# A change to a kernel

A Trainium2 kernel in raw Bass. Each change is traced through the code before it is run; then its result is given, and at the end why.

## The inputs

From the reference program:

~~~python
kernel_name = 'mk_xattn_ffn_d4_seqx_r8_213d5e'
~~~

The reference program's inputs, by name, type and shape:

~~~text
x: float32 [32, 64, 128]
ctx_1024: float32 [32, 64, 128]
mask_SxS2_ff0: float32 [64, 64]
L0_xattn_Lx: float32 [16, 128, 64]
L0_xattn_Ly: float32 [16, 128, 64]
L0_xattn_Lo: float32 [1, 16, 1, 64]
L0_xattn_Tx: float32 [16, 128, 64]
L0_xattn_Ty: float32 [16, 128, 64]
L0_xattn_To0: float32 [1, 16, 1, 64]
L0_xattn_To1: float32 [1, 1, 128]
L0_ffn_Wqkv: float32 [6, 128, 3072]
L0_ffn_q_scale: float32 [6, 64]
L0_ffn_k_scale: float32 [6, 64]
L0_ffn_Wo: float32 [6, 1024, 128]
L0_ffn_ln_g: float32 [6, 128]
L0_ffn_ln_b: float32 [6, 128]
L0_ffn_W1: float32 [6, 128, 682]
L0_ffn_b1: float32 [6, 682]
L0_ffn_W2: float32 [6, 341, 128]
L0_ffn_b2: float32 [6, 128]
L1_xattn_w_q: float32 [128, 128]
L1_xattn_b_q: float32 [128]
L1_xattn_w_k: float32 [128, 128]
L1_xattn_b_k: float32 [128]
L1_xattn_w_v: float32 [128, 128]
L1_xattn_b_v: float32 [128]
L1_xattn_w_out: float32 [128, 128]
L1_xattn_b_out: float32 [128]
L1_ffn_weight: float8_e4m3fn [128, 128]
L1_ffn_weight_scale: float32 []
L1_ffn_bias: float32 [128]
L2_xattn_Wq: float32 [128, 128]
L2_xattn_Wk: float32 [128, 128]
L2_xattn_Wv: float32 [128, 128]
L2_xattn_Wo: float32 [128, 128]
L2_xattn_bo: float32 [128]
L2_ffn_Wfc_s: float32 [128, 512]
L2_ffn_bfc_s: float32 [512]
L2_ffn_Wproj_s: float32 [512, 128]
L2_ffn_bproj_s: float32 [128]
L2_ffn_Wr: float32 [128, 8]
L2_ffn_Wfc: float32 [8, 128, 512]
L2_ffn_bfc: float32 [8, 512]
L2_ffn_Wproj: float32 [8, 512, 128]
L2_ffn_bproj: float32 [8, 128]
L3_xattn_Wq: float32 [128, 128]
L3_xattn_bq: float32 [128]
L3_xattn_Wk: float32 [128, 128]
L3_xattn_bk: float32 [128]
L3_xattn_Wv: float32 [128, 128]
L3_xattn_bv: float32 [128]
L3_xattn_Wo: float32 [128, 128]
L3_xattn_bo: float32 [128]
L3_ffn_Wp: float32 [128, 128]
L3_ffn_sim_matrix: float32 [8, 128]
L3_ffn_temperature: float32 []
L3_ffn_W1: float32 [8, 128, 512]
L3_ffn_b1: float32 [8, 512]
L3_ffn_W2: float32 [8, 512, 128]
L3_ffn_b2: float32 [8, 128]
~~~

## The kernel

This version passes the check below. Parts that the changes do not touch are left out, as marked.

~~~python
from contextlib import ExitStack
import numpy as np
import concourse.bass as bass
from concourse import mybir
F32 = mybir.dt.float32
BF16 = mybir.dt.bfloat16
I32 = mybir.dt.int32
ALU = mybir.AluOpType
ACT = mybir.ActivationFunctionType
AX = mybir.AxisListType
P = 128
SEQ = 64
TILES = 16
HEADS, HD = 16, 64
PAIRS = HEADS // 2
DEPTH = 6
# ... lines 17 to 20 left out
PHANTOM = 2
class Names:
    pass
def build(nc, a, out):
    ctx = ExitStack()
    with ctx:
        def sb(name, shape, dt=F32):
            return ctx.enter_context(nc.sbuf_tensor(name, shape, dt))
        def pb(name, shape, dt=F32):
# ... lines 30 to 32 left out
        def sem(name, first=0):
            s = ctx.enter_context(nc.semaphore(name))
            if first:
                primed.append((s, first))
            return s
        k.x = sb("x_all", [P, TILES, P])
        k.y = sb("y_all", [P, TILES, P])
        k.ident = sb("ident", [P, P])
        k.shift = sb("shift", [P, P])
        k.ones = sb("ones", [1, P])
# ... lines 43 to 46 left out
        k.stats = sb("stats", [P, 2, 6])
        k.mv = sb("mv", [P, 2, 2])
        k.rstd = sb("rstd", [P, 2, 1])
        k.normed = sb("normed", [P, 2, P])
# ... lines 51 to 53 left out
        k.v2 = sb("v2", [P, 2, 2, 512])
        k.logit = sb("logit", [P, 2, HEADS, SEQ])
        k.prob = sb("prob", [P, 2, HEADS, SEQ])
        k.probT = sb("probT", [P, PAIRS, P])
        k.oT = sb("oT", [P, PAIRS, P])
        k.top = sb("top", [P, 2, HEADS])
        k.den = sb("den", [P, 2, HEADS])
        k.rden = sb("rden", [P, 2, HEADS])
        k.w0 = pb("w0", [P, 1024])
        k.w1 = pb("w1", [P, 1024])
        k.w2 = pb("w2", [P, 1024])
        k.pt = pb("pt", [P, 512])
        k.py = pb("py", [P, 512])
        k.m_fc = sb("m_fc", [P, 9, 512])
        k.a_ly, k.a_lx, k.a_tx, k.a_ty = (k.m_fc[:, 2 * i:2 * i + 2, :].rearrange("p a n -> p (a n)")
                                          for i in range(4))
        k.a_tx = k.a_tx.rearrange("p (a n) -> p a n", a=2)
        k.a_ty = k.a_ty.rearrange("p (h n) -> p h n", h=PAIRS)
        k.a_lo = sb("a_lo", [P, PAIRS])
        k.a_to0 = sb("a_to0", [P, PAIRS])
        k.a_to1 = sb("a_to1", [1, P])
        k.a_mask = sb("a_mask", [P, SEQ])
# ... lines 76 to 160 left out
        k.xT_psum = sem("xT_psum", PHANTOM)
# ... lines 162 to 164 left out
        k.v_psum = sem("v_psum", PHANTOM)
        k.qT_ready = sem("qT_ready", PHANTOM)
        k.kT_ready = sem("kT_ready", PHANTOM)
        k.v_ready = sem("v_ready", PHANTOM)
        k.s_psum = sem("s_psum", PHANTOM)
        k.masked = sem("masked", PHANTOM)
        k.top_ready = sem("top_ready", PHANTOM)
        k.shifted = sem("shifted", PHANTOM)
        k.exp_ready = sem("exp_ready", PHANTOM)
        k.den_ready = sem("den_ready", PHANTOM)
        k.rden_ready = sem("rden_ready", PHANTOM)
        k.prob_ready = sem("prob_ready", PHANTOM)
        k.pT_psum = sem("pT_psum", PHANTOM)
        k.pT_ready = sem("pT_ready", PHANTOM)
        k.o_psum = sem("o_psum", PHANTOM)
        k.oT_ready = sem("oT_ready", PHANTOM)
        k.y_psum = sem("y_psum", PHANTOM)
        k.updated = sem("updated", PHANTOM)
        k.ctx_loaded = [sem("ctx_even"), sem("ctx_odd")]
        k.norm = Names()
        k.norm.stat = sem("norm_stat", PHANTOM)
        k.norm.mv = sem("norm_mv", PHANTOM)
        k.norm.eps = sem("norm_eps", PHANTOM)
        k.norm.rstd = sem("norm_rstd", PHANTOM)
        k.norm.normed = sem("norm_normed", PHANTOM)
        k.all_stat = sem("all_stat")
        k.all_mv = sem("all_mv")
        k.all_eps = sem("all_eps")
        k.all_rstd = sem("all_rstd")
        k.all_normed = sem("all_normed")
# ... lines 195 to 202 stand in the diff
        k.k_squared = sem("k_squared", B)
        k.q_turned = sem("q_turned", B)
        k.k_turned = sem("k_turned", B)
        k.q_norm2 = sem("q_norm2", B)
        k.k_norm2 = sem("k_norm2", B)
        k.newton_step = sem("newton_step", NEWTON * B)
        k.q_added = sem("q_added", B)
        k.k_added = sem("k_added", B)
        k.q_final = sem("q_final", B)
        k.k_final = sem("k_final", B)
        k.qT_psum = sem("qT_psum", B)
        k.kT_psum = sem("kT_psum", B)
# ... lines 215 to 231 left out
        k.d.xT_psum = sem("small_xT_psum", PHANTOM)
# ... lines 233 to 235 left out
        k.d.v_psum = sem("small_v_psum", PHANTOM)
        k.d.q_ready = sem("small_q_ready", PHANTOM)
        k.d.k8_ready = sem("small_k8_ready", PHANTOM)
        k.d.v_ready = sem("small_v_ready", PHANTOM)
        k.d.s_psum = sem("small_s_psum", PHANTOM)
        k.d.top = sem("small_top", PHANTOM)
        k.d.shifted = sem("small_shifted", PHANTOM)
        k.d.exp = sem("small_exp", PHANTOM)
        k.d.den = sem("small_den", PHANTOM)
        k.d.rden = sem("small_rden", PHANTOM)
        k.d.pT_psum = sem("small_pT_psum", PHANTOM)
        k.d.pT_ready = sem("small_pT_ready", PHANTOM)
        k.d.o_psum = sem("small_o_psum", PHANTOM)
        k.d.rows = sem("small_rows", PHANTOM)
        k.d.o_turned = sem("small_o_turned", PHANTOM)
        k.d.oT_ready = sem("small_oT_ready", PHANTOM)
        k.d.y_psum = sem("small_y_psum", PHANTOM)
        k.d.updated = sem("small_updated", PHANTOM)
# ... lines 254 to 303 left out
        def _(sp):
            sync_program(nc, sp, k, a, out)
        @block.tensor
        def _(pe):
            tensor_program(nc, pe, k)
        @block.scalar
        def _(act):
            scalar_program(nc, act, k)
        @block.vector
        def _(dve):
            vector_program(nc, dve, k)
        @block.gpsimd
        def _(pool):
            for s, first in primed:
                pool.sem_inc(s, first)
            gpsimd_program(nc, pool, k)
def steps(eng, first, step):
    with eng.Fori(1, TILES - 2, 2) as t:
# ... lines 322 to 364 stand in the diff
    eng.wait_ge(k.consts, 5)
    eng.wait_ge(s, value)
def link(dve, k, instruction):
    k.links += 1
    instruction.then_inc(k.vector_link, 1)
    dve.wait_ge(k.vector_link, k.links)
def scores_tensor(pe, k, s):
    for h in range(PAIRS):
        for p in range(2):
            for b in range(2):
                r = slice(64 * p, 64 * p + 64)
                c = slice(64 * b, 64 * b + 64)
# ... lines 377 to 408 stand in the diff
        act.wait_ge(k.k_psum, T + 1)
# ... lines 410 to 449 stand in the diff
    pool.tensor_tensor(flat, flat, k.rden[:, s, :, None].broadcast_to([P, HEADS, SEQ]),
                       ALU.mult).then_inc(k.prob_ready, 1)
def stats_vector(dve, k, n, T, s, rows):
    dve.bn_stats(k.stats[:, s, :], rows).then_inc(n.stat, 1)
    wait_apart(dve, k, n.stat, T + 1)
    dve.bn_aggr(k.mv[:, s, :], k.stats[:, s, :]).then_inc(n.mv, 1)
def normalise_vector(dve, k, n, T, s, rows, to):
    dve.wait_ge(n.rstd, T + 1)
    return dve.tensor_scalar(to, rows, k.mv[:, s, 0:1], k.rstd[:, s, :], ALU.subtract, ALU.mult)
def rstd_gpsimd(pool, k, n, T, s):
    pool.wait_ge(n.mv, T + 1)
    pool.tensor_tensor(k.rstd[:, s, :], k.mv[:, s, 1:2], k.eps[:, 0:1], ALU.add).then_inc(n.eps, 1)
# ... lines 462 to 503 stand in the diff
    dve.wait_ge(k.all_stat, n * TILES)
    for t in range(TILES):
        agg = dve.bn_aggr(k.mv4[:, t, :], k.stats4[:, t, :])
    agg.then_inc(k.all_mv, 1)
    dve.wait_ge(k.all_rstd, n)
    for t in range(TILES):
        last = dve.tensor_scalar(k.y[:, t, :], k.x[:, t, :], k.mv4[:, t, 0:1], k.rstd4[:, t:t + 1],
                                 ALU.subtract, ALU.mult)
    last.then_inc(k.all_normed, 1)
def fresh_gpsimd(pool, k, n):
    pool.wait_ge(k.all_mv, n)
    pool.tensor_tensor(k.rstd4[:, :], k.mv4[:, :, 1], k.eps[:, 0:1].broadcast_to([P, TILES]),
                       ALU.add).then_inc(k.all_eps, 1)
    pool.wait_ge(k.all_eps, n)
    pool.tensor_tensor(k.rstd4[:, :], k.rstd4[:, :], k.power[:, 0:1].broadcast_to([P, TILES]),
                       ALU.pow).then_inc(k.all_rstd, 1)
BEHIND = 3
def local_steps(eng, first, step):
    def single(i):
        step(first + i, i % 2, i, [0 <= i + n < TILES for n in (2, 1, 0, -1, -2, -3)])
    every = [True] * 6
    for i in range(3):
        single(i)
    with eng.Fori(3, TILES - 4, 2) as t:
        step(first + t, 1, t, every)
        step(first + t + 1, 0, t + 1, every)
    for i in range(TILES - 3, TILES + BEHIND):
        single(i)
def local_tensor(pe, k, first):
    def step(T, s, t, has):
        _, after, this, before, before2, before3 = has
        if this:
            pe.wait_ge(k.half_shifted, T + 1)
            if before2:
                pe.wait_ge(k.qT_ready, T - 1)
# ... lines 539 to 611 left out
        if before:
            wait_apart(pe, k, k.kT_ready, T)
            pe.wait_ge(k.qT_ready, T)
# ... lines 615 to 620 left out
            for h in range(PAIRS):
                for p in range(2):
                    for b in range(2):
                        r = slice(64 * p, 64 * p + 64)
                        c = slice(64 * b, 64 * b + 64)
                        mm = pe.matmul(k.w1[c, 512 * p + 64 * h:512 * p + 64 * h + 64], k.qT[r, 1 - s, h, c],
                                       k.kT[r, 1 - s, h, c], start=False, stop=True, skip_group_check=True)
            mm.then_inc(k.s_psum, 1)
    def rows(pairs):
        for h in pairs:
            mm = pe.matmul(k.py[:, 0:P], k.oT[:, h, :], k.b_wo[:, h, :], start=(h == 0), stop=(h == PAIRS - 1))
        return mm
    def turn_y(T, s):
        pe.wait_ge(k.y_copied, T + 1)
        pe.wait_ge(k.half_shifted, T)
        pe.transpose(k.pt[:, 0:P], k.ytile[:, s, :], k.ident[:, :]).then_inc(k.xT_psum, 1)
# ... lines 637 to 639 left out
    local_steps(pe, first, step)
def local_scalar(act, k, first, qfirst):
    def copy_y(T, s, t):
        act.copy(k.ytile[:, s, :], tile(k.y, t)).then_inc(k.y_copied, 1)
    def shift(T, s):
        act.wait_ge(k.xT_psum, T + 1)
        act.copy(k.sT[0:64, s, :], k.pt[0:64, 0:P])
        act.copy(k.sT[64:P, s, :].rearrange("p (b n) -> p b n", b=2)[:, :, 1:SEQ],
                 k.pt[64:P, 0:P].rearrange("p (b n) -> p b n", b=2)[:, :, 0:SEQ - 1]).then_inc(k.half_shifted, 1)
# ... lines 649 to 658 stand in the diff
            act.activation(k.sq[:, 0, :, :], k.w0[:, :], ACT.Square).then_inc(k.q_squared, 1)
        if this:
            act.wait_ge(k.k_psum, T + 1)
            act.wait_ge(k.k_norm2, T)
            act.activation(k.sq[:, 1, :, :], k.w1[:, :], ACT.Square).then_inc(k.k_squared, 1)
        if before:
            act.wait_ge(k.v_psum, T)
            act.copy(k.v2[:, 1 - s, :, :], k.w2[:, :]).then_inc(k.v_ready, 1)
        if before:
            act.wait_ge(k.qT_psum, T)
            act.copy(k.qT[:, 1 - s, :, :], k.w0[:, :]).then_inc(k.qT_ready, 1)
        if before2:
            act.wait_ge(k.pT_psum, T - 1)
            act.copy(k.probT[:, :, :], k.w2[:, :]).then_inc(k.pT_ready, 1)
        if before:
            act.wait_ge(k.kT_psum, T)
            act.copy(k.kT[:, 1 - s, :, :], k.w1[:, :]).then_inc(k.kT_ready, 1)
        if after:
            shift(T + 1, 1 - s)
        if after2:
            copy_y(T + 2, s, t + 2)
        if before2:
            act.wait_ge(k.o_psum, T - 1)
            act.wait_ge(k.y_psum, T - 2)
            act.copy(k.oT[:, :, :], k.w2[:, :]).then_inc(k.oT_ready, 1)
# ... lines 684 to 690 left out
def local_vector(dve, k, first):
    def rotate(T, s, i, w, turned, squared, transposed, added):
        dve.wait_ge(squared, T + 1)
        dve.wait_ge(transposed, T - 1)
        heads = w[:, :].rearrange("p (h d) -> p h d", d=HD)
        dve.tensor_tensor(k.straights[s][:, i, :, :], heads,
                          k.rot[:, 2 * i, None, :].broadcast_to([P, HEADS, HD]), ALU.mult)
        dve.wait_ge(added, T)
        half = HD // 2
        for to, of in ((slice(0, half), slice(half, HD)), (slice(half, HD), slice(0, half))):
            last = dve.tensor_tensor(k.turned[:, i, :, to], heads[:, :, of],
                                     k.rot[:, 2 * i + 1, None, to].broadcast_to([P, HEADS, half]), ALU.mult)
        last.then_inc(turned, 1)
    def reciprocal_norms(T, s):
# ... lines 705 to 711 left out
        dve.tensor_scalar(r.bitcast(I32), m.bitcast(I32), -0.5, float(0x5f3759df), ALU.mult,
                          ALU.add).then_inc(k.newton_step, 1)
        for n in range(3):
            dve.wait_ge(k.newton_step, T * NEWTON + (2 + 3 * n))
            dve.tensor_tensor(u, r, r, ALU.mult).then_inc(k.newton_step, 1)
            dve.wait_ge(k.newton_step, T * NEWTON + (3 + 3 * n))
            dve.scalar_tensor_tensor(out=u, in0=u, scalar=-0.5, in1=m, op0=ALU.mult,
                                     op1=ALU.mult).then_inc(k.newton_step, 1)
            dve.wait_ge(k.newton_step, T * NEWTON + (4 + 3 * n))
            dve.scalar_tensor_tensor(out=r, in0=u, scalar=1.5, in1=r, op0=ALU.add,
                                     op1=ALU.mult).then_inc(k.newton_step, 1)
# ... lines 723 to 746 stand in the diff
            for i, norm2 in enumerate((k.q_norm2, k.k_norm2)):
                dve.tensor_reduce(k.norm2[:, i, :], k.sq[:, i, :, :], AX.X, ALU.add).then_inc(norm2, 1)
            reciprocal_norms(T, s)
        if before3:
            dve.wait_ge(k.y_psum, T - 2)
            dve.tensor_tensor(tile(k.y, t - 3), tile(k.y, t - 3), k.py[:, 0:P], ALU.add).then_inc(k.updated, 1)
    dve.wait_ge(k.b_loaded, B_LOADS * (first - PHANTOM))
# ... lines 754 to 756 left out
    local_steps(dve, first, step)
def local_gpsimd(pool, k, first):
    def norm(T, s, i, added, final):
        pool.wait_ge(added, T + 1)
        pool.tensor_tensor(k.straights[s][:, i, :, :], k.straights[s][:, i, :, :],
                           k.rnorms[:, s, i, :, None].broadcast_to([P, HEADS, HD]), ALU.mult).then_inc(final, 1)
    def add(T, s, i, turned, added):
        pool.wait_ge(turned, T + 1)
        pool.tensor_tensor(k.straights[s][:, i, :, :], k.straights[s][:, i, :, :], k.turned[:, i, :, :],
                           ALU.add).then_inc(added, 1)
    def step(T, s, t, has):
        _, _, this, before, before2, _ = has
        if before:
            pool.wait_ge(k.newton_step, T * NEWTON)
            norm(T - 1, 1 - s, 0, k.q_added, k.q_final)
            norm(T - 1, 1 - s, 1, k.k_added, k.k_final)
        if before2:
            softmax_scale_gpsimd(pool, k, T - 2, s)
        if this:
            add(T, s, 0, k.q_turned, k.q_added)
            add(T, s, 1, k.k_turned, k.k_added)
    local_steps(pool, first, step)
QUADS = TILES // 4
def gated_tensor(pe, k, first, qfirst):
    def front(Q, q, s):
        pe.wait_ge(k.xnT_ready, Q)
        pe.matmul(k.pt[:, 0:256].rearrange("p (j d) -> p j d", j=4), k.shift[:, :], k.y[:, 4 * q:4 * q + 4, 64:P],
                  start=True, stop=True).then_inc(k.sh_psum, 1)
        pe.wait_ge(k.quad_normed, Q + 1)
        pe.wait_ge(k.xs_high, Q + 1)
        for j in range(4):
            mm = pe.transpose(k.pt[:, j * P:(j + 1) * P], k.xs[:, s, j, :], k.ident[:, :])
        mm.then_inc(k.quad_turned, 1)
# ... lines 790 to 814 left out
def gated_scalar(act, k, first, qfirst):
    def front(Q, q, s):
        act.wait_ge(k.quad_turned, Q - 1)
        act.copy(k.xs[:, s, :, 0:64], k.y[:, 4 * q:4 * q + 4, 0:64]).then_inc(k.xs_low, 1)
        act.wait_ge(k.sh_psum, Q + 1)
        act.copy(k.xs[:, s, :, 64:P], k.pt[:, 0:256].rearrange("p (j d) -> p j d", j=4)).then_inc(k.xs_high, 1)
# ... lines 821 to 833 left out
def gated_vector(dve, k, first, qfirst):
    def front(Q, q, s):
        dve.wait_ge(k.xs_low, Q + 1)
        dve.wait_ge(k.xs_high, Q + 1)
        for j in range(4):
            last = dve.bn_stats(k.stats4[:, 4 * s + j, :], k.xs[:, s, j, :])
        last.then_inc(k.quad_stat, 1)
        wait_apart(dve, k, k.quad_stat, Q + 1)
        for j in range(4):
            last = dve.bn_aggr(k.mv4[:, 4 * s + j, :], k.stats4[:, 4 * s + j, :])
        last.then_inc(k.quad_mv, 1)
        dve.wait_ge(k.quad_rstd, Q + 1)
        for j in range(4):
            last = dve.tensor_scalar(k.xs[:, s, j, :], k.xs[:, s, j, :], k.mv4[:, 4 * s + j, 0:1],
                                     k.rstd4[:, 4 * s + j:4 * s + j + 1], ALU.subtract, ALU.mult)
        last.then_inc(k.quad_normed, 1)
        dve.wait_ge(k.quad_turned, Q + 1)
        dve.tensor_scalar(k.xnT[:, s, :], k.pt[:, :], k.c_cols[:, 0:1], k.c_cols[:, 1:2],
                          ALU.mult, ALU.add).then_inc(k.xnT_ready, 1)
    def hidden(Q):
        for c, (at, n) in enumerate(CHUNKS):
            dve.wait_ge(k.gated, 3 * Q + (c + 1))
            dve.wait_ge(k.out_psum, Q)
            dve.scalar_tensor_tensor(out=k.hid[0:n, c, :], in0=(k.w0, k.w1, k.w2)[c][0:n, 512:1024],
                                     scalar=k.c_cols[0:n, 2 + c:3 + c], in1=k.gate[0:n, c, :],
                                     op0=ALU.add, op1=ALU.mult).then_inc(k.hid_ready, 1)
    def output(Q, q):
        dve.wait_ge(k.out_psum, Q + 1)
        rows = k.y[:, 4 * q:4 * q + 4, :].rearrange("p j n -> p (j n)")
        dve.tensor_tensor(rows, rows, k.py[:, :], ALU.add).then_inc(k.y_done, 1)
    dve.wait_ge(k.c_loaded, C_LOADS * (first - PHANTOM))
    front(qfirst, 0, 0)
    for q in range(QUADS):
        if q + 1 < QUADS:
            front(qfirst + (q + 1), q + 1, (q + 1) % 2)
        hidden(qfirst + q)
        output(qfirst + q, q)
def gated_gpsimd(pool, k, first, qfirst):
    for q in range(QUADS):
        Q, s = qfirst + q, q % 2
        r = k.rstd4[:, 4 * s:4 * s + 4]
        pool.wait_ge(k.quad_mv, Q + 1)
# ... lines 876 to 890 stand in the diff
        pe.wait_ge(k.norm.normed, T + (TILES + 1))
        pe.wait_ge(d.v_ready, T)
        pe.transpose(k.pt[:, 0:P], k.normed[:, s, :], k.ident[:, :]).then_inc(d.xT_psum, 1)
        pe.wait_ge(k.ctx_loaded[s], 8 * (T - s - first) + (16 + 128 * (n + 1)))
        if ahead:
            pe.wait_ge(d.oT_ready, T - ahead)
        pe.matmul(k.w0[:, 512:512 + P], k.s_w[:, n, 1, :], k.ctxT[:, s, :], start=True, stop=True).then_inc(d.k_psum, 1)
        pe.wait_ge(d.xT_ready, T + 1)
        if ahead:
            pe.wait_ge(d.rows, T - ahead)
        pe.matmul(k.w0[:, 0:P], k.s_w[:, n, 0, :], k.xT[:, s, :], start=True, stop=True).then_inc(d.q_psum, 1)
# ... lines 902 to 907 left out
    def scores(T, s):
# ... lines 909 to 912 left out
        pe.wait_ge(d.shifted, T)
# ... lines 914 to 918 left out
        mm.then_inc(d.s_psum, 1)
    def turn(T, s):
        pe.wait_ge(d.exp, T + 1)
        pe.wait_ge(d.pT_ready, T)
# ... lines 923 to 925 left out
        mm.then_inc(d.pT_psum, 1)
    def attend(T, s, ahead):
        if not isinstance(T, int):
            pe.to_reg(T + 1 + ahead)
        wait_apart(pe, k, d.pT_ready, T + 1)
        pe.wait_ge(d.q_ready, T + 1 + ahead)
        for h in range(PAIRS):
            for b in range(2):
                mm = pe.matmul(k.w0[64 * b:64 * b + 64, 16 * h:16 * h + 16], k.probT[:, h, 64 * b:64 * b + 64],
                               k.s_v[:, s, b, h, :, :].rearrange("p a d -> p (a d)"), start=True, stop=True)
        mm.then_inc(d.o_psum, 1)
    def rows(T, ahead):
        pe.wait_ge(d.rows, T + 1)
        pe.wait_ge(d.k8_ready, T + 1 + ahead)
        pe.transpose(k.w0[:, 512:512 + P], k.s_rows[:, :], k.ident[:, :]).then_inc(d.o_turned, 1)
        pe.wait_ge(d.oT_ready, T + 1)
        pe.wait_ge(d.updated, T)
        pe.matmul(k.py[:, 0:P], k.s_oT[:, :], k.s_w[:, n, 3, :], start=True, stop=False)
        pe.matmul(k.py[:, 0:P], k.ones[0:1, :], k.s_bo[0:1, n, :], start=False, stop=True).then_inc(d.y_psum, 1)
    def step(T, s, t, has):
        _, after, this, before = has
        if this:
            scores(T, s)
        if before:
            turn(T - 1, 1 - s)
        if after:
            front(T + 1, 1 - s)
        if before:
            attend(T - 1, 1 - s, 2 if after else 1 if this else 0)
        if after:
            values(T + 1, 1 - s)
        if before:
# ... lines 958 to 964 stand in the diff
        act.wait_ge(d.xT_psum, T + 1)
        act.copy(k.xT[:, s, :], k.pt[:, 0:P]).then_inc(d.xT_ready, 1)
        act.wait_ge(d.q_psum, T + 1)
        act.activation(k.s_qT[:, s, :], k.w0[:, 0:P], ACT.Identity, bias=k.s_cols[:, n, 0:1]).then_inc(d.q_ready, 1)
    def values(T, s):
        act.wait_ge(d.v_psum, T + 1)
        for p in range(2):
            last = act.copy(k.s_v[64 * p:64 * p + 64, s, :, :, p, :],
                            k.pt[64 * p:64 * p + 64, 0:P].rearrange("p (b h d) -> p b h d", b=2, d=8))
        last.then_inc(d.v_ready, 1)
    def step(T, s, t, has):
        _, after, this, before = has
        if before:
            act.wait_ge(d.pT_psum, T)
            act.wait_ge(d.o_psum, T - 1)
            act.copy(k.probT[:, :, :], k.w2[:, :]).then_inc(d.pT_ready, 1)
        if after:
            front(T + 1, 1 - s)
        if this:
            act.wait_ge(d.shifted, T + 1)
            act.activation(k.prob[:, s, :, :], k.logit[:, s, :, :], ACT.Exp, scale=scale).then_inc(d.exp, 1)
        if after:
            values(T + 1, 1 - s)
        if before:
            act.wait_ge(d.o_turned, T)
            act.wait_ge(d.y_psum, T - 1)
            act.activation(k.s_oT[:, :], k.w0[:, 512:512 + P], ACT.Identity,
# ... lines 992 to 998 stand in the diff
        stats_vector(dve, k, k.norm, T + TILES, s, tile(k.x, t))
    def normalise(T, s, t):
        dve.wait_ge(d.xT_psum, T - 1)
        normalise_vector(dve, k, k.norm, T + TILES, s, tile(k.x, t), k.normed[:, s, :]).then_inc(k.norm.normed, 1)
    def keys(T, s):
        dve.wait_ge(d.k_psum, T + 1)
        dve.scalar_tensor_tensor(out=k.s_k8[:, s, :, :], in0=k.w0[:, None, 512:512 + P].broadcast_to([P, 8, P]),
                                 scalar=k.s_cols[:, n, 1:2], in1=k.member[:, :, None].broadcast_to([P, 8, P]),
                                 op0=ALU.add, op1=ALU.mult).then_inc(d.k8_ready, 1)
    def step(T, s, t, has):
        after2, after, this, before = has
        if this:
            logits = k.w1[:, :].rearrange("p (h m) -> p h m", m=SEQ)
            dve.wait_ge(d.s_psum, T + 1)
            dve.tensor_reduce(k.top[:, s, :], logits, AX.X, ALU.max).then_inc(d.top, 1)
            dve.wait_ge(d.top, T + 1)
            dve.tensor_tensor(k.logit[:, s, :, :], logits, k.top[:, s, :, None].broadcast_to([P, HEADS, SEQ]),
                              ALU.subtract).then_inc(d.shifted, 1)
        if after2:
            stats(T + 2, s, t + 2)
        if after:
            keys(T + 1, 1 - s)
        if before:
            dve.wait_ge(d.exp, T)
            dve.tensor_reduce(k.den[:, 1 - s, :], k.prob[:, 1 - s, :, :], AX.X, ALU.add).then_inc(d.den, 1)
            dve.wait_ge(d.den, T)
            dve.reciprocal(k.rden[:, 1 - s, :], k.den[:, 1 - s, :]).then_inc(d.rden, 1)
            dve.wait_ge(d.o_psum, T)
            dve.wait_ge(d.rden, T)
            dve.wait_ge(d.o_turned, T - 1)
            dve.tensor_tensor(k.s_rows[:, :].rearrange("p (h d) -> p h d", d=8),
                              k.w0[:, 0:P].rearrange("p (h d) -> p h d", d=8),
                              k.rden[:, 1 - s, :, None].broadcast_to([P, HEADS, 8]), ALU.mult).then_inc(d.rows, 1)
        if after2:
            normalise(T + 2, s, t + 2)
        if before:
            dve.wait_ge(d.y_psum, T)
            dve.tensor_tensor(tile(k.x, t - 1), tile(k.x, t - 1), k.py[:, 0:P], ALU.add).then_inc(d.updated, 1)
    for i in range(2):
# ... lines 1038 to 1044 stand in the diff
        rstd_gpsimd(pool, k, k.norm, T + TILES, s)
    step(first, 0, 0)
    steps(pool, first, step)
def quantise_vector(dve, k):
    q = k.quant
    w = k.s_w[:, 2, :, :]
    dve.tensor_reduce(k.wmax[:, :], w, AX.X, ALU.max, apply_absolute_value=True).then_inc(q.wmax, 1)
    dve.wait_ge(q.turned, 1)
    link(dve, k, dve.tensor_reduce(k.wmaxT[:, :], k.pt[0:4, 0:P], AX.X, ALU.max))
    dve.tensor_scalar(k.wdiag[:, :], k.ident[0:4, 0:4], k.wmaxT[:, 0:1], None, ALU.mult).then_inc(q.diag, 1)
    dve.wait_ge(q.spread, 1)
    link(dve, k, dve.tensor_scalar(k.wstep[:, :], k.pt[:, P:P + 4], 1.0 / 127.0, None, ALU.mult))
    link(dve, k, dve.reciprocal(k.wrstep[:, :], k.wstep[:, :]))
    wide = (lambda c: c[:, :, None].broadcast_to([P, 4, P]))
    link(dve, k, dve.tensor_tensor(w, w, wide(k.wrstep), ALU.mult))
    link(dve, k, dve.tensor_scalar(w, w, 12582912.0, 12582912.0, ALU.add, ALU.subtract))
    link(dve, k, dve.tensor_scalar(w, w, -128.0, 127.0, ALU.max, ALU.min))
    dve.tensor_tensor(w, w, wide(k.wstep), ALU.mult).then_inc(q.done, 1)
def quantise_tensor(pe, k):
    pe.wait_ge(k.quant.wmax, 1)
    pe.transpose(k.pt[0:4, 0:P], k.wmax[:, :], k.ident[:, :]).then_inc(k.quant.turned, 1)
# ... lines 1066 to 1068 left out
def fp8_weight_vector(dve, k):
# ... lines 1070 to 1077 left out
    dve.scalar_tensor_tensor(out=k.f_w[:, :], in0=k.f_low[:, :], scalar=1.0, in1=k.f_val[:, :],
                             op0=ALU.add, op1=ALU.mult).then_inc(k.f.weight, 1)
def fp8_vector(dve, k):
# ... lines 1081 to 1096 left out
    for t in range(TILES):
# ... lines 1098 to 1100 left out
        last = dve.scalar_tensor_tensor(out=k.x[:, t, :], in0=w[:, (t % 8) * P:(t % 8 + 1) * P],
# ... lines 1102 to 1109 left out
        mm = pe.transpose(turned[:, t * P:(t + 1) * P], k.f_q[:, t, :], k.ident16[:, :])
# ... lines 1111 to 1116 left out
        mm = pe.matmul(w[:, (t % 8) * P:(t % 8 + 1) * P], k.f_qT[:, t, :], k.f_w[:, :], start=True, stop=True)
# ... lines 1118 to 1156 left out
    bank = (lambda i: k.w2[:, 512 * (i % 2):512 * (i % 2) + 512])
# ... lines 1158 to 1187 left out
        mm = pe.transpose(w[0:ne, (t % 8) * P:(t % 8 + 1) * P], k.m_gate[:, t, 0:ne], k.ident[:, :])
# ... lines 1189 to 1196 left out
        mm = pe.matmul(w[:, (t % 8) * P:(t % 8 + 1) * P], k.m_gateT[0:ne, t * P:(t + 1) * P], k.m_brow[0:ne, :],
                       start=True, stop=True)
# ... lines 1199 to 1234 left out
def gates_vector(dve, k, e, similar):
# ... lines 1236 to 1248 left out
    pairs = [P, TILES, 8, 8]
# ... lines 1250 to 1266 left out
def experts_vector(dve, k, e, ne, similar):
# ... lines 1268 to 1280 left out
    for c in range(2):
        dve.wait_ge(e.bias_psum, c + 1)
        rows = k.x[:, 8 * c:8 * c + 8, :].rearrange("p t n -> p (t n)")
        dve.tensor_tensor(rows, rows, (k.w2, k.w0)[c][:, :], ALU.add).then_inc(e.done, 1)
    dve.wait_ge(e.done, 2)
def experts_gpsimd(pool, k, e, ne, similar):
# ... lines 1287 to 1295 left out
    with pool.Fori(0, QUADS) as q:
        for i in range(ne):
            G = q * ne + (e.first + i)
            rows = k.x[:, bass.ds(q * 4, 4), :]
# ... lines 1300 to 1330 left out
def small_ctx(sp, k, a, n):
    first, ctx = PHANTOM + TILES * n, a["ctxT"]
    before = (k.v_psum, PHANTOM + TILES) if n == 0 else (k.d.v_psum, first)
# ... lines 1334 to 1342 left out
def load_experts(sp, k, a, n, e, ne):
    pairs = [(k.m_fc[:, 0:ne, :], a[f"m{n}_fc"]), (k.m_proj[:, 0:ne, :, :], a[f"m{n}_proj"]),
# ... lines 1345 to 1353 left out
    first = PHANTOM
# ... lines 1355 to 1477 left out
def tables():
    f = np.float32
    half = np.arange(0, HD, 2, dtype=f)
# ... lines 1481 to 1494 left out
def layout(i):
# ... lines 1496 to 1514 left out
    w2 = np.zeros((DEPTH, 3 * P, P), np.float32)
# ... lines 1516 to 1536 left out
    both = (lambda routed, shared: np.concatenate([routed, shared[None]]))
# ... lines 1538 to 1561 left out
~~~

## The check

Each version is built for the chip and then run in the instruction-level simulator with its race detector on. The run must end, and the outputs must be finite and agree with the reference within bounds. A version can fail by a data race, a semaphore race, a deadlock, NaN or inf, wrong values, a read of memory that it has not written, or a refusal by the build. The simulator fills memory that was never written with NaN and refuses most reads of bytes that still belong to an earlier tile. The race detector takes semaphore waits and drains, with what follows from them, as order. Queue order serves between TensorE's matmuls and transposes, except in the row-tile case below; on another engine it does not order a compute instruction's write after an earlier compute instruction's read, whatever the distance. It also counts as data races, when nothing orders them, two engines on one PSUM bank and 32-partition quadrant, reads included; two matmuls from different row tiles of one tiling mode into one bank and quadrant; and two Pool instructions in which different Q7 cores both read or both write the same 16 partitions, the cores being counted from each operand's start partition. A wait on an engine's compute instruction covers its earlier compute instructions. Most reads of SBUF or PSUM bytes last written under another tensor's name are refused, padding included.

## Change 1, to the kernel above

~~~diff
--- before.py
+++ after.py
@@ -195,8 +195,8 @@
         B = PHANTOM + TILES
         k.b_loaded = sem("b_loaded")
         k.rot_ready = sem("rot_ready")
-        k.low_shifted = sem("low_shifted", B)
-        k.low_exp = sem("low_exp", B)
+        k.low_shifted = sem("low_shifted", PHANTOM)
+        k.low_exp = sem("low_exp", PHANTOM)
         k.y_copied = sem("y_copied", B)
         k.half_shifted = sem("half_shifted", B)
         k.q_squared = sem("q_squared", B)
@@ -322,43 +322,88 @@
         step(first + t, 1, t)
         step(first + t + 1, 0, t + 1)
     step(first + (TILES - 1), 1, TILES - 1)
+def short_steps(eng, first, step):
+    def single(i):
+        step(first + i, i % 2, i, [0 <= i + n < TILES for n in (2, 1, 0, -1)])
+    single(0)
+    with eng.Fori(1, TILES - 4, 2) as t:
+        step(first + t, 1, t, [True] * 4)
+        step(first + t + 1, 0, t + 1, [True] * 4)
+    for i in range(TILES - 3, TILES + 1):
+        single(i)
 def tile(ap, t):
     return ap[:, t, :] if isinstance(t, int) else ap[:, bass.ds(t, 1), :].rearrange("p a n -> p (a n)")
 def cross0_tensor(pe, k, first):
-    def front(T, s):
+    def turn_x(T, s):
         pe.wait_ge(k.norm.normed, T + 1)
         pe.wait_ge(k.xT_ready, T)
         pe.transpose(k.pt[:, 0:P], k.normed[:, s, :], k.ident[:, :]).then_inc(k.xT_psum, 1)
+    def front(T, s, before):
         pe.wait_ge(k.xT_ready, T + 1)
-        pe.wait_ge(k.oT_ready, T - 1)
+        if before:
+            pe.wait_ge(k.oT_ready, T - 1)
         for h in range(PAIRS):
             mm = pe.matmul(k.w0[:, h * P:(h + 1) * P], k.a_ly[:, h * P:(h + 1) * P], k.xT[:, s, :],
                            start=True, stop=True)
         mm.then_inc(k.q_psum, 1)
         pe.wait_ge(k.ctx_loaded[s], 8 * (T - s - first) + 16)
         pe.wait_ge(k.masked, T)
+        if before:
+            pe.wait_ge(k.pT_ready, T - 1)
+        else:
+            pe.wait_ge(k.v_ready, T)
         for h in range(PAIRS):
             mm = pe.matmul(k.w1[:, h * P:(h + 1) * P], k.a_lx[:, h * P:(h + 1) * P], k.ctxT[:, s, :],
                            start=True, stop=True)
         mm.then_inc(k.k_psum, 1)
-        pe.wait_ge(k.pT_ready, T - 1)
         for b in range(2):
             for p in range(2):
                 mm = pe.matmul(k.w2[64 * p:64 * p + 64, 512 * b:512 * b + 512],
                                k.ctxT[:, s, 64 * b:64 * b + 64], k.a_tx[:, p, :], start=True, stop=True)
         mm.then_inc(k.v_psum, 1)
-    def step(T, s, t):
-        front(T, s)
-        attend_tail_tensor(pe, k, T - 1, 1 - s, k.a_ty, k.a_to1, k.qT_ready)
-        wait_apart(pe, k, k.qT_ready, T + 1)
-        pe.wait_ge(k.kT_ready, T + 1)
-        scores_tensor(pe, k, s)
-    front(first, 0)
-    pe.wait_ge(k.qT_ready, first + 1)
-    pe.wait_ge(k.kT_ready, first + 1)
-    scores_tensor(pe, k, 0)
-    steps(pe, first, step)
-    attend_tail_tensor(pe, k, first + TILES - 1, 1, k.a_ty, k.a_to1, k.qT_ready, ahead=0)
+    def rows(pairs):
+        for h in pairs:
+            mm = pe.matmul(k.py[:, 0:P], k.oT[:, h, :], k.a_ty[:, h, :], start=(h == 0), stop=False)
+        return mm
+    def step(T, s, t, has):
+        after2, after, this, before = has
+        if this:
+            wait_apart(pe, k, k.qT_ready, T + 1)
+            pe.wait_ge(k.kT_ready, T + 1)
+            scores_tensor(pe, k, s)
+        if after:
+            front(T + 1, 1 - s, before)
+        if before:
+            pe.wait_ge(k.oT_ready, T)
+            pe.wait_ge(k.updated, T - 1)
+            rows(range(PAIRS // 2))
+        if this:
+            pe.wait_ge(k.prob_ready, T + 1)
+            pe.wait_ge(k.v_ready, T + 2 if after else T + 1)
+            for h in range(PAIRS):
+                mm = pe.transpose(k.w2[:, h * P:(h + 1) * P],
+                                  k.prob[:, s, 2 * h:2 * h + 2, :].rearrange("p a m -> p (a m)"), k.ident[:, :])
+            mm.then_inc(k.pT_psum, 1)
+            wait_apart(pe, k, k.pT_ready, T + 1)
+            pe.wait_ge(k.qT_ready, T + 2 if after else T + 1)
+            for n in range(PAIRS):
+                for p in range(2):
+                    h = (n + 4 * p) % PAIRS
+                    for b in range(2):
+                        r = slice(64 * p, 64 * p + 64)
+                        mm = pe.matmul(k.w0[r, h * P + 64 * b:h * P + 64 * b + 64],
+                                       k.v2[r, s, b, 64 * h:64 * h + 64], k.probT[r, h, 64 * b:64 * b + 64],
+                                       start=True, stop=True)
+            mm.then_inc(k.o_psum, 1)
+        if after2:
+            turn_x(T + 2, s)
+        if before:
+            rows(range(PAIRS // 2, PAIRS))
+            pe.matmul(k.py[:, 0:P], k.ones[0:1, :], k.a_to1[0:1, :], start=False, stop=True).then_inc(k.y_psum, 1)
+    turn_x(first, 0)
+    turn_x(first + 1, 1)
+    front(first, 0, False)
+    short_steps(pe, first, step)
 def wait_apart(eng, k, s, value):
     if not isinstance(value, int):
         eng.to_reg(value)
@@ -377,32 +422,8 @@
                 mm = pe.matmul(k.w1[c, 512 * p + 64 * h:512 * p + 64 * h + 64], k.qT[r, s, h, c],
                                k.kT[r, s, h, c], start=True, stop=True)
     mm.then_inc(k.s_psum, 1)
-def attend_tail_tensor(pe, k, T, s, w_out, b_out, w0_free, ahead=1):
-    pe.wait_ge(k.prob_ready, T + 1)
-    pe.wait_ge(k.v_ready, T + 1 + ahead)
-    for h in range(PAIRS):
-        mm = pe.transpose(k.w2[:, h * P:(h + 1) * P], k.prob[:, s, 2 * h:2 * h + 2, :].rearrange("p a m -> p (a m)"), k.ident[:, :])
-    mm.then_inc(k.pT_psum, 1)
-    wait_apart(pe, k, k.pT_ready, T + 1)
-    pe.wait_ge(w0_free, T + 1 + ahead)
-    for n in range(PAIRS):
-        for p in range(2):
-            h = (n + 4 * p) % PAIRS
-            for b in range(2):
-                r = slice(64 * p, 64 * p + 64)
-                mm = pe.matmul(k.w0[r, h * P + 64 * b:h * P + 64 * b + 64], k.v2[r, s, b, 64 * h:64 * h + 64],
-                               k.probT[r, h, 64 * b:64 * b + 64], start=True, stop=True)
-    mm.then_inc(k.o_psum, 1)
-    pe.wait_ge(k.oT_ready, T + 1)
-    pe.wait_ge(k.updated, T)
-    for h in range(PAIRS):
-        mm = pe.matmul(k.py[:, 0:P], k.oT[:, h, :], w_out[:, h, :],
-                       start=(h == 0), stop=(b_out is None and h == PAIRS - 1))
-    if b_out is not None:
-        mm = pe.matmul(k.py[:, 0:P], k.ones[0:1, :], b_out[0:1, :], start=False, stop=True)
-    mm.then_inc(k.y_psum, 1)
 def cross0_scalar(act, k, first):
-    def front(T, s):
+    def turned_x(T, s):
         act.wait_ge(k.xT_psum, T + 1)
         act.copy(k.xT[:, s, :], k.pt[:, 0:P]).then_inc(k.xT_ready, 1)
     def fill(T, s):
@@ -410,40 +431,43 @@
         act.copy(k.kT[:, s, :, :], k.w1[:, :]).then_inc(k.kT_ready, 1)
         act.wait_ge(k.v_psum, T + 1)
         act.copy(k.v2[:, s, :, :], k.w2[:, :]).then_inc(k.v_ready, 1)
-    def step(T, s, t):
-        front(T, s)
-        exp_scalar(act, k, T - 1, 1 - s, 0.125)
-        fill(T, s)
-        probT_scalar(act, k, T - 1)
-    front(first, 0)
+    def step(T, s, t, has):
+        after2, after, this, _ = has
+        if this:
+            exp_scalar(act, k, T, s, 0.125)
+        if after:
+            fill(T + 1, 1 - s)
+        if this:
+            act.wait_ge(k.pT_psum, T + 1)
+            act.wait_ge(k.o_psum, T)
+            act.copy(k.probT[:, :, :], k.w2[:, :]).then_inc(k.pT_ready, 1)
+        if after2:
+            turned_x(T + 2, s)
+    turned_x(first, 0)
+    turned_x(first + 1, 1)
     fill(first, 0)
-    steps(act, first, step)
-    exp_scalar(act, k, first + TILES - 1, 1, 0.125)
-    probT_scalar(act, k, first + TILES - 1)
+    short_steps(act, first, step)
+HALVES = [slice(0, HEADS // 2), slice(HEADS // 2, HEADS)]
 def exp_scalar(act, k, T, s, scale):
-    act.wait_ge(k.shifted, T + 1)
-    act.activation(k.prob[:, s, :, :], k.logit[:, s, :, :], ACT.Exp, scale=scale).then_inc(k.exp_ready, 1)
-def probT_scalar(act, k, T):
-    act.wait_ge(k.pT_psum, T + 1)
-    act.wait_ge(k.o_psum, T)
-    act.copy(k.probT[:, :, :], k.w2[:, :]).then_inc(k.pT_ready, 1)
-def softmax_shift_vector(dve, k, T, s, mask):
-    dve.wait_ge(k.s_psum, T + 1)
-    flat = k.logit[:, s, :, :]
-    dve.tensor_tensor(flat.rearrange("p (h a) m -> p a h m", a=2),
-                      k.w1[:, :].rearrange("p (a h m) -> p a h m", a=2, m=SEQ),
-                      mask[:, None, None, :].broadcast_to([P, 2, PAIRS, SEQ]), ALU.add).then_inc(k.masked, 1)
-    dve.wait_ge(k.masked, T + 1)
-    dve.tensor_reduce(k.top[:, s, :], flat, AX.X, ALU.max).then_inc(k.top_ready, 1)
+    for heads, shifted, ready in zip(HALVES, (k.low_shifted, k.shifted), (k.low_exp, k.exp_ready)):
+        act.wait_ge(shifted, T + 1)
+        act.activation(k.prob[:, s, heads, :], k.logit[:, s, heads, :], ACT.Exp, scale=scale).then_inc(ready, 1)
+def softmax_shift_vector(dve, k, T, s, logits):
+    dve.tensor_reduce(by_pair(k.top[:, s, :]), logits, AX.X, ALU.max).then_inc(k.top_ready, 1)
     dve.wait_ge(k.top_ready, T + 1)
-    dve.tensor_tensor(flat, flat, k.top[:, s, :, None].broadcast_to([P, HEADS, SEQ]),
-                      ALU.subtract).then_inc(k.shifted, 1)
+    for i, (heads, shifted) in enumerate(zip(HALVES, (k.low_shifted, k.shifted))):
+        dve.tensor_tensor(by_pair(k.logit[:, s, heads, :]), logits[:, 4 * i:4 * i + 4, :, :],
+                          by_pair(k.top[:, s, heads])[:, :, :, None].broadcast_to([P, PAIRS // 2, 2, SEQ]),
+                          ALU.subtract).then_inc(shifted, 1)
 def softmax_sum_vector(dve, k, T, s):
-    dve.wait_ge(k.exp_ready, T + 1)
-    dve.tensor_reduce(k.den[:, s, :], k.prob[:, s, :, :], AX.X,
-                      ALU.add).then_inc(k.den_ready, 1)
+    for heads, ready in zip(HALVES, (k.low_exp, k.exp_ready)):
+        dve.wait_ge(ready, T + 1)
+        last = dve.tensor_reduce(k.den[:, s, heads], k.prob[:, s, heads, :], AX.X, ALU.add)
+    last.then_inc(k.den_ready, 1)
     dve.wait_ge(k.den_ready, T + 1)
     dve.reciprocal(k.rden[:, s, :], k.den[:, s, :]).then_inc(k.rden_ready, 1)
+def by_pair(ap):
+    return ap.rearrange("p (h a) m -> p h a m" if len(ap.shape) == 3 else "p (h a) -> p h a", a=2)
 def softmax_scale_gpsimd(pool, k, T, s):
     pool.wait_ge(k.rden_ready, T + 1)
     flat = k.prob[:, s, :, :]
@@ -462,42 +486,56 @@
     pool.wait_ge(n.eps, T + 1)
     pool.tensor_tensor(k.rstd[:, s, :], k.rstd[:, s, :], k.power[:, 0:1], ALU.pow).then_inc(n.rstd, 1)
 def cross0_vector(dve, k, first):
-    def norm(T, s, t):
-        rows = tile(k.x, t)
-        stats_vector(dve, k, k.norm, T, s, rows)
-        dve.wait_ge(k.xT_psum, T - 1)
-        normalise_vector(dve, k, k.norm, T, s, rows, k.normed[:, s, :]).then_inc(k.norm.normed, 1)
+    def stats(T, s, t):
+        stats_vector(dve, k, k.norm, T, s, tile(k.x, t))
+    def normalise(T, s, t, before):
+        if before:
+            dve.wait_ge(k.xT_psum, T - 1)
+        normalise_vector(dve, k, k.norm, T, s, tile(k.x, t), k.normed[:, s, :]).then_inc(k.norm.normed, 1)
     def q_bias(T, s):
         dve.wait_ge(k.q_psum, T + 1)
         dve.tensor_tensor(k.qT[:, s, :, :], k.w0[:, :].rearrange("p (h n) -> p h n", n=P),
                           k.a_lo[:, :, None].broadcast_to([P, PAIRS, P]), ALU.add).then_inc(k.qT_ready, 1)
-    def tail(T, t):
-        dve.wait_ge(k.o_psum, T + 1)
-        dve.wait_ge(k.y_psum, T)
-        dve.tensor_tensor(k.oT[:, :, :], k.w0[:, :].rearrange("p (h n) -> p h n", n=P),
-                          k.a_to0[:, :, None].broadcast_to([P, PAIRS, P]), ALU.add).then_inc(k.oT_ready, 1)
-        dve.wait_ge(k.y_psum, T + 1)
-        dve.tensor_tensor(tile(k.x, t), tile(k.x, t), k.py[:, 0:P], ALU.add).then_inc(k.updated, 1)
-    def step(T, s, t):
-        norm(T, s, t)
-        softmax_shift_vector(dve, k, T - 1, 1 - s, k.a_mask)
-        q_bias(T, s)
-        softmax_sum_vector(dve, k, T - 1, 1 - s)
-        tail(T - 1, t - 1)
-    norm(first, 0, 0)
+    def step(T, s, t, has):
+        after2, after, this, before = has
+        if this:
+            dve.wait_ge(k.s_psum, T + 1)
+            logits = by_pair(k.logit[:, s, :, :])
+            dve.tensor_tensor(logits.rearrange("p h a m -> p a h m"),
+                              k.w1[:, :].rearrange("p (a h m) -> p a h m", a=2, m=SEQ),
+                              k.a_mask[:, None, None, :].broadcast_to([P, 2, PAIRS, SEQ]), ALU.add).then_inc(k.masked, 1)
+            dve.wait_ge(k.masked, T + 1)
+            softmax_shift_vector(dve, k, T, s, logits)
+            softmax_sum_vector(dve, k, T, s)
+        if after2:
+            stats(T + 2, s, t + 2)
+        if after:
+            q_bias(T + 1, 1 - s)
+        if after2:
+            normalise(T + 2, s, t + 2, True)
+        if this:
+            dve.wait_ge(k.o_psum, T + 1)
+            dve.wait_ge(k.y_psum, T)
+            dve.tensor_tensor(k.oT[:, :, :], k.w0[:, :].rearrange("p (h n) -> p h n", n=P),
+                              k.a_to0[:, :, None].broadcast_to([P, PAIRS, P]), ALU.add).then_inc(k.oT_ready, 1)
+        if before:
+            dve.wait_ge(k.y_psum, T)
+            dve.tensor_tensor(tile(k.x, t - 1), tile(k.x, t - 1), k.py[:, 0:P], ALU.add).then_inc(k.updated, 1)
+    for i in range(2):
+        stats(first + i, i, i)
+        normalise(first + i, i, i, False)
     q_bias(first, 0)
-    steps(dve, first, step)
-    last = first + TILES - 1
-    softmax_shift_vector(dve, k, last, 1, k.a_mask)
-    softmax_sum_vector(dve, k, last, 1)
-    tail(last, TILES - 1)
+    short_steps(dve, first, step)
 def cross0_gpsimd(pool, k, first):
-    def step(T, s, t):
-        rstd_gpsimd(pool, k, k.norm, T, s)
-        softmax_scale_gpsimd(pool, k, T - 1, 1 - s)
+    def step(T, s, t, has):
+        after2, _, this, _ = has
+        if this:
+            softmax_scale_gpsimd(pool, k, T, s)
+        if after2:
+            rstd_gpsimd(pool, k, k.norm, T + 2, s)
     rstd_gpsimd(pool, k, k.norm, first, 0)
-    steps(pool, first, step)
-    softmax_scale_gpsimd(pool, k, first + TILES - 1, 1)
+    rstd_gpsimd(pool, k, k.norm, first + 1, 1)
+    short_steps(pool, first, step)
 def fresh_vector(dve, k, n):
     with dve.Fori(0, TILES) as t:
         dve.bn_stats(tile(k.stats4, t), tile(k.x, t)).then_inc(k.all_stat, 1)
@@ -649,10 +687,7 @@
     def step(T, s, t, has):
         after2, after, this, before, before2, _ = has
         if before2:
-            for half, (shifted, ready) in enumerate(((k.low_shifted, k.low_exp), (k.shifted, k.exp_ready))):
-                heads = slice(8 * half, 8 * half + 8)
-                act.wait_ge(shifted, T - 1)
-                act.activation(k.prob[:, s, heads, :], k.logit[:, s, heads, :], ACT.Exp, scale=8.0).then_inc(ready, 1)
+            exp_scalar(act, k, T - 2, s, 8.0)
         if this:
             act.wait_ge(k.q_psum, T + 1)
             act.wait_ge(k.q_norm2, T)
@@ -723,24 +758,9 @@
     def step(T, s, t, has):
         _, _, this, _, before2, before3 = has
         if before2:
-            scores = k.w1[:, :].rearrange("p (a h m) -> p h a m", a=2, m=SEQ)
-            by_pair = (lambda ap: ap.rearrange("p (h a) m -> p h a m", a=2) if len(ap.shape) == 3
-                       else ap.rearrange("p (h a) -> p h a", a=2))
             dve.wait_ge(k.s_psum, T - 1)
-            dve.tensor_reduce(by_pair(k.top[:, s, :]), scores, AX.X, ALU.max).then_inc(k.top_ready, 1)
-            dve.wait_ge(k.top_ready, T - 1)
-            for half, shifted in enumerate((k.low_shifted, k.shifted)):
-                heads, pairs = slice(8 * half, 8 * half + 8), slice(4 * half, 4 * half + 4)
-                dve.tensor_tensor(by_pair(k.logit[:, s, heads, :]), scores[:, pairs, :, :],
-                                  by_pair(k.top[:, s, heads])[:, :, :, None].broadcast_to([P, PAIRS // 2, 2, SEQ]),
-                                  ALU.subtract).then_inc(shifted, 1)
-            for half, ready in enumerate((k.low_exp, k.exp_ready)):
-                heads = slice(8 * half, 8 * half + 8)
-                dve.wait_ge(ready, T - 1)
-                last = dve.tensor_reduce(k.den[:, s, heads], k.prob[:, s, heads, :], AX.X, ALU.add)
-            last.then_inc(k.den_ready, 1)
-            dve.wait_ge(k.den_ready, T - 1)
-            dve.reciprocal(k.rden[:, s, :], k.den[:, s, :]).then_inc(k.rden_ready, 1)
+            softmax_shift_vector(dve, k, T - 2, s, k.w1[:, :].rearrange("p (a h m) -> p h a m", a=2, m=SEQ))
+            softmax_sum_vector(dve, k, T - 2, s)
         if this:
             rotate(T, s, 0, k.w0, k.q_turned, k.q_squared, k.qT_psum, k.q_added)
             rotate(T, s, 1, k.w1, k.k_turned, k.k_squared, k.kT_psum, k.k_added)
@@ -876,15 +896,6 @@
         pool.tensor_tensor(r, k.mv4[:, 4 * s:4 * s + 4, 1], k.eps[:, 0:4], ALU.add).then_inc(k.quad_eps, 1)
         pool.wait_ge(k.quad_eps, Q + 1)
         pool.tensor_tensor(r, r, k.power[:, 0:4], ALU.pow).then_inc(k.quad_rstd, 1)
-def small_steps(eng, first, step):
-    def single(i):
-        step(first + i, i % 2, i, [0 <= i + n < TILES for n in (2, 1, 0, -1)])
-    single(0)
-    with eng.Fori(1, TILES - 4, 2) as t:
-        step(first + t, 1, t, [True] * 4)
-        step(first + t + 1, 0, t + 1, [True] * 4)
-    for i in range(TILES - 3, TILES + 1):
-        single(i)
 def small_tensor(pe, k, n):
     d, first = k.d, PHANTOM + TILES * n
     def front(T, s, ahead=2):
@@ -958,7 +969,7 @@
             rows(T - 1, 2 if after else 1 if this else 0)
     front(first, 0, ahead=0)
     values(first, 0)
-    small_steps(pe, first, step)
+    short_steps(pe, first, step)
 def small_scalar(act, k, n, scale):
     d, first = k.d, PHANTOM + TILES * n
     def front(T, s):
@@ -992,7 +1003,7 @@
                            bias=k.s_cols[:, n, 2:3]).then_inc(d.oT_ready, 1)
     front(first, 0)
     values(first, 0)
-    small_steps(act, first, step)
+    short_steps(act, first, step)
 def small_vector(dve, k, n):
     d, first = k.d, PHANTOM + TILES * n
     def stats(T, s, t):
@@ -1038,7 +1049,7 @@
         stats(first + i, i, i)
         normalise(first + i, i, i)
     keys(first, 0)
-    small_steps(dve, first, step)
+    short_steps(dve, first, step)
 def small_gpsimd(pool, k, n):
     first = PHANTOM + TILES * n
     def step(T, s, t):
~~~

### Trace

1. Hunks in order.
- Semaphores: `low_shifted` and `low_exp` are primed with 2 instead of B=18.
- `short_steps` is the old `small_steps`, moved up.
- `cross0_tensor`: the transpose is split off as `turn_x` (pt), `front` takes `before`, and the py group is split around the probT/o work (w2, w0).
- `attend_tail_tensor` and `probT_scalar` go; `exp_scalar` works in two halves.
- `softmax_shift_vector`, `softmax_sum_vector` and `by_pair` become shared.
- `cross0_scalar`, `cross0_vector` and `cross0_gpsimd` get the new skew: normalising runs two tiles ahead, the x update one behind.
- Local scalar and vector code calls the helpers. The small layers call `short_steps`.

2. Primed counts. Cross0 starts at first=2 and now adds 16 to each low semaphore, giving 18, the value they were primed with. Tile T takes `low_shifted` from T to T+1. Local code waited T-1 for tile T-2, and `exp_scalar(act, k, T - 2, s, 8.0)` waits (T-2)+1, the same. Could DVE's first increment precede the prime? Pool primes before any `rstd_gpsimd`, and DVE waits `n.rstd` in the preamble, so it is ordered. Each low semaphore keeps a single producer.

3. Loop coverage. `single(0)`; Fori t=1,3,..,11 covers 1..12; singles cover 13..16. At 12, after2 names tile 14, in range. At 14 after2 is off; at 15 after is off; at 16 only before remains. Slots follow parity. T+2 shares slot s, T+1 has 1-s.

4. Preamble. DVE does stats and normalise for tiles 2 and 3; Pool runs both rstd calls in that order. PE turns 2, waits `xT_ready` 3, turns 3, then `front(2)`. ACT copies both xT, then fills. DVE `q_bias(2)` waits q_psum 3. No engine waits on a later act of another. The unconditional `v_ready` wait at T=2 is met by the prime; the dropped `oT_ready` wait asked for 1, already primed.

5. w0. Step 2: scores waits `qT_ready` 3, so q(2) has been read before `front(3, 1, False)` writes w0; the missing oT wait costs nothing. o(2) waits `qT_ready` 4, so q(3) is out. Step 3: `front(4, 0, True)` waits `oT_ready` 3, DVE's read of o(2). Middle, T=9: q(10) waits oT 9 (tile 8), and o(9) waits qT 11. Last, T=17: o(17) waits qT 18, already seen. DVE and PE never share the banks unordered.

6. w1. k(T+1) waits `masked` T+1, DVE's only w1 read of tile T, since the new shift reads `logit`. Scores(T+1) waits `kT_ready` T+2, ACT's copy. The row-tiled scores are separated from the full-array k matmuls by those waits.

7. w2. v(3) waits `v_ready` 3, the copy of v(2). v(4) waits `pT_ready` 3. Transposes of T wait `v_ready` T+2, so v(T+1) has left. At T=17 the wait is 18, set by `fill(17)`. v2[1-s] is overwritten by ACT after `v_psum` T+2, whose matmuls follow o(T-1) on PE; matmuls complete in program order by the Trainium skill's TensorE page, and the wait covers the earlier ones. The same holds for kT through k_psum, and for qT through q_psum. probT waits `o_psum` T.

8. Does splitting the py group lose the partial sum? `rows(range(4))` starts with start=True at h=0; between the halves PE writes w2, w0 and pt. Pools w0, w1, w2 take two banks each, and pt and py one each, eight in total. The PSUM page says first_mm clears only its own bank, so py's bits survive. The second half has start False. The group opens after `updated` T-1, the read of tile T-2. oT is rewritten by DVE only after `y_psum` T, raised by the last matmul of tile T-1.

9. Is there a cycle around that wait? DVE step T waits y_psum T after o_psum T+1. PE between them does `turn_x(T+2)`, needing normed T+3, which DVE issued earlier in the same step, and xT_ready T+2, which ACT did at the end of step T-1. Before o, PE needs prob_ready T+1 (Pool, after DVE's rden) and v_ready T+2 (ACT fill, after exp T). Normalise(T+2) needs Pool rstd after scale(T), whose rden precedes it on DVE. `xT_psum` T+1 is old. No cycle is formed. At T=2, y_psum 2 is primed; at T=18 PE waits oT 18 and updated 17, both given in DVE step 17.

10. Norm buffers on DVE, where queue order does not cover a write after a read. `stats(T+2)` rewrites mv[s], read by normalise(T). Normalise(T) leads to turn_x(T), xT_ready and q_psum T+1, which `q_bias(T)` waited for in step T-1, or in the preamble for T=2. That closes mv, and rstd on Pool through n.mv. The stats slot is closed by rstd(T). normed[s] waits xT_psum T+1, tile T's transpose. xT[s], rewritten by ACT after xT_psum T+3, follows q matmul(T) on PE. pt waits `xT_ready` T+2 for the copy of T+1.

11. Softmax on DVE. The mask add writes logit[s]; `wait_ge(k.masked, T + 1)` precedes the reduce; `top_ready` precedes the in-place subtracts, so the reduce has finished reading. The two subtracts hit heads 0-7 and 8-15, disjoint. Does top[s] get rewritten while subtract(T-2) reads it? ACT's exp(T-2) waited on it and DVE waited on both exps. den[s] and rden[s] from T-2 are closed through Pool, PE and o_psum T-1. `last.then_inc(k.den_ready` covers both reduces. prob[s] is free by ACT's pT_psum T-1 wait, behind Pool's scale.

12. Shapes. logits is [P,8,2,64] with free steps 128,64,1; its permuted view [P,2,8,64] matches w1 and the mask. The reduce yields [P,8,2], matching by_pair(top). Halves are [P,4,2,64] on all three operands. In local code the w1 view is the former `scores`. The scale factors 0.125 and 8.0 are kept. Every operand belongs to DVE or ACT, both allowed PSUM.

13. Context. T=2 and 3 ask 16, T=4 asks 32, as before; its DMA lines are left out, as are the waits on x and on layer change. Final counts of masked, updated, y_psum, oT_ready and xT_psum remain 18, and the last DVE action is still updated 18. PE has observed xT_ready, pT_ready, oT_ready and prob_ready at 18, so local code meets w0, w1, w2 and pt free. Whether left-out lines name the removed functions cannot be read; no printed line does.

14. Weighing: no fault was found on any traced schedule. The riskiest new access is `stats(T+2)` rewriting mv[s] ahead of the xT_psum wait; it is closed by `dve.wait_ge(k.q_psum, T + 1)` in q_bias one step earlier. Next is the split py group, closed by `dve.wait_ge(k.y_psum, T)` before oT. The forecast is a pass, with the remaining risk in left-out lines.

Verdict before the run: it passes the check (chance of passing: 88 in 100).

### Result

The version passed the check.

## Why change 1 passed

A near version failed with a data race:

~~~text
PsumBankConflict: PSUM bank conflict (core 0): PE WRITE(w2) and the earlier Activation READ(w2) both use PSUM bank 4, partitions 0-31, and nothing orders them: the earlier instruction is Activation instruction #4 and engine PE is only synchronized with Activation instructions through #3.
Prior Instruction I-4293 : ACT TensorCopy wait:S[v_psum]>=3 out=[dt.float32@v2_set:[[2048, 128], [1, 1024]]] in=[dt.float32@w2_set:[[1024, 128], [1, 1024]]]  update:S[v_ready]++1
[cut]
~~~

From that version to this one:

~~~diff
--- before.py
+++ after.py
@@ -351,4 +351,6 @@
         if before:
             pe.wait_ge(k.pT_ready, T - 1)
+        else:
+            pe.wait_ge(k.v_ready, T)
         for h in range(PAIRS):
             mm = pe.matmul(k.w1[:, h * P:(h + 1) * P], k.a_lx[:, h * P:(h + 1) * P], k.ctxT[:, s, :],
~~~

The easiest place to break was the first call of `step`. PE calls `front(T + 1, 1 - s, before)` with T=2 and `before` False, so `pe.wait_ge(k.pT_ready, T - 1)` is skipped, yet v(3) goes to w2 while ACT may still be copying v(2) out of it. The else branch, `pe.wait_ge(k.v_ready, T)`, asks for 3 there. `v_ready` is primed with 2, so only the copy in `fill(first, 0)` meets it.

The near version lacks exactly that branch. Its message names the ACT copy that waits `v_psum` >= 3 and updates `v_ready`, ACT instruction #4. The preamble order is xT, xT, kT, v2. PE had only `kT_ready` 3 from `scores_tensor`'s guard, which is instruction #3.

The rule is the checker's: two engines on one PSUM bank and quadrant must be ordered. The Trainium skill's PSUM page states the same hazard for the chip.

Later trips are held otherwise. Transposes of tile T wait `v_ready` T+2, so v(T+1) has been copied. The next v matmuls wait for the probT copy through `pT_ready`.

The split py group also holds: only py matmuls write that bank, and the second half carries start=False.

The trace in hindsight. Step 7 decided it: "v(3) waits `v_ready` 3, the copy of v(2)" is the very order that the near version lacked. One step has false words. Step 4 calls the wait "unconditional"; it stands under `else:` and runs only for `front(first, 0, False)` and the `front` of tile T=3. Its claim that the prime meets it at T=2 is right. Step 14 ranked the mv rewrite and the py split as riskiest, but the near run shows that the w2 handover was the fragile place. Step 13 left open whether unprinted lines name removed functions; the pass settles that for the build and this run. Steps 5, 6 and 9 to 11 agree with the recount.

To carry over. When a software pipeline makes a wait conditional on an earlier tile, run the first trips without that tile and check, for each PSUM tensor written, that some remaining wait covers the last read by another engine; a wait on that engine's preceding copy is one instruction short.
